# Layer-norm affine moved from ScalarE to VectorE, with one ScalarE Relu per column group

A Trainium2 kernel in raw Bass, reviewed for correctness before it was run.

## The reference

~~~python
import numpy as np
import jax
import jax.numpy as jnp
def _softmax(x, axis=-1):
    return jax.nn.softmax(x, axis=axis)
def _gelu(x):
    return jax.nn.gelu(x, approximate=True)
def _silu(x):
    return jax.nn.silu(x)
def _sigmoid(x):
    return jax.nn.sigmoid(x)
def _layernorm(x, axis=-1, eps=1e-05):
    m = jnp.mean(x, axis=axis, keepdims=True)
    v = jnp.var(x, axis=axis, keepdims=True)
    return (x - m) / jnp.sqrt(v + eps)
def _scatter_add(tgt, idx, src, axis=0):
    return tgt.at[idx].add(src)
def _segment_sum(src, seg, n):
    return jax.ops.segment_sum(src, seg, n)
kernel_name = 'mk_adj_preln_d1_adj_r2_a017d9'
def setup_inputs(seed: int=0):
    np.random.seed(seed)
    _w = jnp.asarray
    def _rec_inputs():
        import jax
        import jax.numpy as jnp
        _gk = jax.random.key(seed)
        x = -0.0002928 + 1 * jax.random.normal(jax.random.fold_in(_gk, 1), (8192, 256), jnp.float32)
        _w = (1.0 + jnp.arange(8192, dtype=jnp.float32)) ** (-0.5)
        _w = _w / _w.mean()
        _pij = jnp.clip(0.000244141 * _w[:, None] * _w[None, :], 0.0, 1.0)
        _a = jax.random.uniform(jax.random.fold_in(_gk, 2), (8192, 8192)) < _pij
        _a = jnp.logical_or(_a, jnp.eye(8192, dtype=bool))
        _af = _a.astype(jnp.float32)
        _af = _af * jax.random.uniform(jax.random.fold_in(_gk, 3), (8192, 8192), jnp.float32, 0.05, 1)
        adj = _af
        return (x, adj)
    x, adj = _rec_inputs()
    def _L0_gnn_setup():
        import jax, jax.numpy as jnp
        import numpy as np
        EPS = 1e-08
        key = jax.random.key(seed)
        k1, k2, k3, k4 = jax.random.split(key, 4)
        N, IN, OUT = (4096, 256, 256)
        x = jax.random.normal(k1, (N, IN), dtype=jnp.float32)
        adj = jax.random.uniform(k2, (N, N), dtype=jnp.float32)
        W = jax.random.normal(k3, (OUT, IN), dtype=jnp.float32) * (1.0 / np.sqrt(IN))
        b = jax.random.normal(k4, (OUT,), dtype=jnp.float32) * 0.01
        return {'x': x, 'adj': adj, 'W': W, 'b': b}
    _L0_gnn_all = _L0_gnn_setup()
    _L0_gnn_in = {k: v for k, v in _L0_gnn_all.items() if k in ('W', 'b')}
    del _L0_gnn_all
    return {'x': x, 'adj': adj, 'L0_gnn_W': _L0_gnn_in['W'], 'L0_gnn_b': _L0_gnn_in['b']}
def reference(x, adj, L0_gnn_W, L0_gnn_b):
    import jax
    import jax.numpy as jnp
    def _L0_gnn_ref(x, adj, W, b):
        import jax, jax.numpy as jnp
        import numpy as np
        EPS = 1e-08
        deg = adj.sum(axis=1)
        dis = (deg + EPS) ** (-0.5)
        a_norm = dis[:, None] * adj * dis[None, :]
        h = a_norm @ x
        return h @ W.T + b
    h = jnp.maximum(_layernorm(x, axis=-1), 0.0)
    x = x + _L0_gnn_ref(h, adj, L0_gnn_W, L0_gnn_b)
    return x
_drawn_inputs = setup_inputs
def setup_inputs(seed=0):
    import zlib
    import numpy as np
    out = dict(_drawn_inputs(seed))
    spreads = {}
    factors = {'L0_gnn_b': 7.393}
    for name, (base, spread) in spreads.items():
        noise = np.random.default_rng([zlib.crc32(name.encode()), seed]).standard_normal(out[name].shape)
        drawn = base * np.exp(spread * noise) if base else spread * noise
        out[name] = jnp.asarray(drawn.astype(out[name].dtype))
    for name, factor in factors.items():
        out[name] = (out[name] * factor).astype(out[name].dtype)
    return out
~~~

## The kernel before

This version passed the check below.

~~~python
from contextlib import ExitStack
import concourse.bass as bass
from concourse import mybir
F32 = mybir.dt.float32
F32R = mybir.dt.float32r
ALU = mybir.AluOpType
ACT = mybir.ActivationFunctionType
AX_X = mybir.AxisListType.X
LN_EPS = 1e-5
DEG_EPS = 1e-8
def gnn_block_kernel(nc, x, adj, W, b, out, part_dram):
    N, FD = x.shape
    T = 128
    B = 32
    Q = T // B
    S = 4
    V = 2
    UC = 1024
    RUN = UC // Q
    M = UC // T
    NC = N // UC
    HC = 2
    G = S * HC
    NQ = N // (S * T)
    QP = NQ // NC
    FH = FD // T
    ONES = 2
    E = 3
    L_UNITS = QP * NC * (NC - 1) // 2 + QP * E
    UNITS = QP * NC * NC
    L_TURNS = NQ
    E_TURN = QP * (E - 1)
    assert QP == 2 and FH == 2 and NC == 8 and M == HC * 4 and NC // 2 == E + 1
    FIRST_M = NC
    D_UNITS = NC + QP * NC * (NC - 1) // 2
    def counted(eng, name, start):
        reg = eng.alloc_register(name)
        eng.reg_mov(reg, start)
        return reg
    adj_rows = adj.rearrange("(r p) c -> p r c", p=T)
    adj_blocks = adj.rearrange("(r i) (c a l) -> a i r c l", i=B, a=Q, l=RUN)
    x_rows = x.rearrange("(r p) f -> p r f", p=T)
    x_cols = x.rearrange("(c a m j) f -> c a j m f", a=Q, m=M, j=B)
    out_rows = out.rearrange("(r p) f -> p r f", p=T)
    with ExitStack() as ctx:
        def sb(name, shape, dt=F32):
            return ctx.enter_context(nc.sbuf_tensor(name, shape, dt))
        def pb(name, shape):
            return ctx.enter_context(nc.psum_tensor(name, shape, F32))
        def sem(name):
            return ctx.enter_context(nc.semaphore(name))
        hs = sb("hs", [T, NC * M, 2 * FD + ONES], F32R)
        mt = sb("mt", [T, S, UC])
        dt_ = sb("dt_", [T, S, UC])
        tt = sb("tt", [T, 2, UC])
        hi = sb("hi", [T, 4, 4 * T], F32R)
        lo = sb("lo", [T, 4, 4 * T], F32R)
        dsum = sb("dsum", [T, QP, S * NC])
        deg = sb("deg", [T, QP, S])
        z = sb("z", [T, Q, QP * S])
        nx = sb("nx", [T, M, FD])
        part = sb("part", [T, S, FD + ONES])
        b_bc = sb("b_bc", [T, FD])
        w_sb = sb("w_sb", [T, FH, FD])
        wT = sb("wT", [T, FH, FD])
        totT = sb("totT", [T, FH, T])
        ident = sb("ident", [T, T])
        same = sb("same", [T, T])
        zeros = sb("zeros", [T, T], F32R)
        stats = sb("stats", [T, M, 6])
        mv = sb("mv", [T, M, 2])
        vare = sb("vare", [T, M])
        rstd = sb("rstd", [T, M])
        shift = sb("shift", [T, M])
        dege = sb("dege", [T, QP * S])
        disq = sb("disq", [T, QP * S])
        mhalf = sb("mhalf", [T, QP * S])
        disx = sb("disx", [T, M])
        dis = sb("dis", [T, NQ * S])
        tot = dt_[:, 0, :].rearrange("p (s f) -> p s f", s=S)
        xb = [dt_[:, v, :].rearrange("p (s f) -> p s f", s=S) for v in (1, 3)]
        res = dt_[:, 2, :].rearrange("p (s f) -> p s f", s=S)
        acc = [pb(f"acc{s}", [T, 512]) for s in range(S)]
        fin_t = pb("fin_t", [T, 512])
        fin_o = pb("fin_o", [T, 512])
        dis_ps = pb("dis_ps", [T, 512])
        m_loaded = [sem(f"m_loaded{v}") for v in range(S // V)]
        p0_loaded = [sem(f"p0_loaded{s}") for s in range(S)]
        d_loaded = [sem(f"d_loaded{s}") for s in range(S)]
        tt_ready = sem("tt_ready")
        hi_ready = sem("hi_ready")
        lo_ready = sem("lo_ready")
        pieces_used = sem("pieces_used")
        p0_summed = sem("p0_summed")
        d_summed = sem("d_summed")
        quad_summed = sem("quad_summed")
        deg_ready = sem("deg_ready")
        dsum_clear = sem("dsum_clear")
        z_ready = sem("z_ready")
        spread_ready = sem("spread_ready")
        dege_ready = sem("dege_ready")
        disq_ready = sem("disq_ready")
        disx_ready = sem("disx_ready")
        dis_ready = sem("dis_ready")
        nx_loaded = sem("nx_loaded")
        stats_done = sem("stats_done")
        mv_done = sem("mv_done")
        vare_ready = sem("vare_ready")
        rstd_ready = sem("rstd_ready")
        shift_ready = sem("shift_ready")
        nx_ready = sem("nx_ready")
        hs_hi = sem("hs_hi")
        hs_ready = sem("hs_ready")
        acc_read = sem("acc_read")
        part_stored = sem("part_stored")
        tot_loaded = sem("tot_loaded")
        tot_used = sem("tot_used")
        totT_ready = sem("totT_ready")
        fin_ready = sem("fin_ready")
        xb_loaded = sem("xb_loaded")
        xb_ready = sem("xb_ready")
        res_ready = sem("res_ready")
        o_ready = sem("o_ready")
        o_stored = sem("o_stored")
        w_loaded = sem("w_loaded")
        b_loaded = sem("b_loaded")
        wT_psum = sem("wT_psum")
        wT_ready = sem("wT_ready")
        ident_ready = sem("ident_ready")
        same_ready = sem("same_ready")
        fills_ready = sem("fills_ready")
        SAME_STEPS = 2 * Q
        FILLS = 5
        block = ctx.enter_context(nc.Block())
        @block.sync
        def _(sp):
            def load_p0(R, c, t, s):
                if t > 0:
                    sp.wait_ge(p0_summed, (t - 1) * S + s + 1)
                sp.dma_start(mt[:, s, :], adj_rows[:, R * S + s, c * UC:(c + 1) * UC]).then_inc(p0_loaded[s], 16)
            def load_m(R, c, u1, v):
                src = [adj_blocks[a, :, bass.ds((R * S + v * V) * Q, V * Q), bass.ds(c, 1), :] for a in range(Q)]
                for a in range(Q):
                    sp.compute_val(src[a].offset * 4)
                if u1 is None:
                    sp.wait_ge(p0_summed, (FIRST_M - 1) * S + (v + 1) * V)
                else:
                    turned = sp.compute_val(u1 * S + (v + 1) * V)
                    sp.wait_ge(tt_ready, turned)
                for a in range(Q):
                    sp.dma_start(mt[a * B:(a + 1) * B, v * V:(v + 1) * V, :].rearrange("i s (b l) -> i (s b) l", b=Q),
                                 src[a].rearrange("i r c l -> i (r c) l")).then_inc(m_loaded[v], 16)
            def load_d(R, c, d1, s):
                src = adj_rows[:, bass.ds(R * S + s, 1), bass.ds(c * UC, UC)]
                sp.compute_val(src.offset * 4)
                if d1 is not None:
                    sp.wait_ge(d_summed, d1 * S + (s + 1))
                sp.dma_start(dt_[:, s:s + 1, :], src).then_inc(d_loaded[s], 16)
            def both(R, i, u1, d1, Rm=None, c=None):
                for v in range(S // V):
                    load_m(R if Rm is None else Rm, i if c is None else c, u1, v)
                    for s in range(v * V, (v + 1) * V):
                        load_d(R, NC - 1 - i, d1, s)
            u_reg = counted(sp, "sp_u", 0)
            d_reg = counted(sp, "sp_d", NC - 1)
            def loop_both(R, first, end):
                with sp.Fori(first, end) as i:
                    both(R, i, sp.snap(u_reg), sp.snap(d_reg))
                    sp.reg_add(u_reg, u_reg, 1)
                    sp.reg_add(d_reg, d_reg, 1)
            def loop_only_d(R, first, end):
                with sp.Fori(first, end) as i:
                    for s in range(S):
                        load_d(R, NC - 1 - i, sp.snap(d_reg), s)
                    sp.reg_add(d_reg, d_reg, 1)
            def loop_only_m(R, first, end):
                with sp.Fori(first, end) as c:
                    for v in range(S // V):
                        load_m(R, c, sp.snap(u_reg), v)
                    sp.reg_add(u_reg, u_reg, 1)
            for R in range(QP):
                for i in range(NC // 2):
                    t = R * (NC // 2) + i
                    for s in range(S):
                        load_d(R, NC - 1 - i, t - 1 if t > 0 else None, s)
                        load_p0(R, i, t, s)
            both(QP, 0, None, NC - 1)
            sp.reg_add(d_reg, d_reg, 1)
            loop_only_d(QP, 1, NC - 1)
            loop_both(QP + 1, 0, 1)
            loop_only_d(QP + 1, 1, NC - 1)
            with sp.Fori(0, QP) as h:
                loop_both(QP * 2 + h, 0, 2)
                loop_only_d(QP * 2 + h, 2, NC - 2)
            with sp.Fori(0, QP) as h:
                loop_both(E * QP + h, 0, E)
                with sp.Fori(0, NC - 2 * E) as c:
                    both(E * QP + h, c + E, sp.snap(u_reg), sp.snap(d_reg), Rm=h, c=c)
                    sp.reg_add(u_reg, u_reg, 1)
                    sp.reg_add(d_reg, d_reg, 1)
                loop_only_m(h, NC - 2 * E, E)
            with sp.Fori(0, QP) as h:
                loop_both(NC // 2 * QP + h, 0, NC // 2)
            with sp.Fori(NC // 2 + 1, NC) as P:
                with sp.Fori(0, QP) as h:
                    loop_both(P * QP + h, 0, NC - P)
                    loop_only_m(P * QP + h, NC - P, P)
            for v in range(S // V):
                load_m(0, E, L_UNITS - 1, v)
            sp.reg_mov(u_reg, L_UNITS)
            loop_only_m(0, E + 1, NC)
            loop_only_m(1, E, NC)
            with sp.Fori(1, NC) as P:
                with sp.Fori(0, QP) as h:
                    loop_only_m(P * QP + h, P, NC)
        @block.tensor
        def _(pe):
            def products(u, c, k, sums):
                s, half = k // HC, k % HC
                end = 2 * FD + (ONES if sums else 0)
                pe.wait_ge(lo_ready, u * G + (k + 1))
                for j in range(4):
                    tile = bass.ds(c * M + (half * 4 + j), 1)
                    for piece, cols in ((hi, (0, FD)), (hi, (FD, end)), (lo, (FD, end))):
                        last = pe.matmul(acc[s][:, 0:cols[1] - cols[0]], piece[:, k % 4, j * T:(j + 1) * T],
                                         hs[:, tile, cols[0]:cols[1]], start=False, stop=True, skip_group_check=True)
                last.then_inc(pieces_used, 1)
            def clear(turn, s):
                if not (isinstance(turn, int) and turn == 0):
                    pe.wait_ge(acc_read, (turn - 1) * S + (s + 1))
                pe.matmul(acc[s][:, 0:2], zeros[:, :], zeros[:, 0:2], start=True, stop=True, skip_group_check=True)
            def spread(P):
                pe.wait_ge(z_ready, (P + 1) * Q)
                pe.matmul(dis_ps[:, 0:QP * S * Q], same[:, :], z[:, :, :], start=True, stop=True
                          ).then_inc(spread_ready, 1)
            def turn_total(n, s):
                pe.wait_ge(acc_read, (n + L_TURNS) * S + (s + 1))
                for f in range(FH):
                    last = pe.transpose(fin_t[:, f * T:(f + 1) * T], tot[:, s, f * T:(f + 1) * T], ident[:, :])
                last.then_inc(tot_used, 1)
            def times_w(n, s):
                pe.wait_ge(totT_ready, n * S + (s + 1))
                for f in range(FH):
                    last = pe.matmul(fin_o[:, 0:FD], totT[:, f, :], wT[:, f, :], start=(f == 0), stop=(f == FH - 1))
                last.then_inc(fin_ready, 1)
            def unit(u, c, turn=None, finish=None, spreads=None, new_h=False, sums=False):
                if new_h:
                    pe.wait_ge(hs_ready, (c + 1) * M)
                for k in range(G):
                    if turn is not None and k % HC == 0:
                        clear(turn, k // HC)
                    products(u, c, k, sums)
                    if spreads is not None and k == 2:
                        spread(spreads)
                    if finish is not None:
                        if 2 <= k <= 5:
                            times_w(finish, k - 2)
                        if 1 <= k <= 4:
                            turn_total(finish, k - 1)
            pe.wait_ge(ident_ready, 2)
            pe.wait_ge(same_ready, SAME_STEPS)
            pe.wait_ge(fills_ready, FILLS)
            pe.wait_ge(w_loaded, 16)
            for f in range(FH):
                for o in range(FH):
                    last = pe.transpose(fin_t[:, (f * FH + o) * T:(f * FH + o + 1) * T],
                                        w_sb[:, o, f * T:(f + 1) * T], ident[:, :])
            last.then_inc(wT_psum, 1)
            pe.wait_ge(wT_ready, 1)
            spread(0)
            for h in range(QP):
                unit(h, 0, turn=h, new_h=True, sums=True)
            u_reg = counted(pe, "pe_u", QP)
            def next_unit(c, **kw):
                unit(pe.snap(u_reg), c, **kw)
                pe.reg_add(u_reg, u_reg, 1)
            def loop_units(first, end, **kw):
                with pe.Fori(first, end) as c:
                    next_unit(c, **kw)
            for h in range(QP):
                next_unit(0, turn=QP + h, spreads=1 if h == 0 else None, sums=True)
                next_unit(1, new_h=True, sums=True)
            for h in range(QP):
                next_unit(0, turn=E_TURN + 2 * h, spreads=E - 1 if h == 0 else None, sums=True)
                loop_units(1, E, new_h=True, sums=True)
                next_unit(0, turn=E_TURN + 2 * h + 1, sums=True)
                loop_units(1, E, sums=True)
            with pe.Fori(E + 1, NC) as P:
                for h in range(QP):
                    next_unit(0, turn=P * QP + h, spreads=P - 1 if h == 0 else None, sums=True)
                    loop_units(1, P, new_h=True, sums=True)
            unit(L_UNITS, E, turn=L_TURNS, spreads=NC - 1)
            pe.reg_mov(u_reg, L_UNITS + 1)
            loop_units(E + 1, NC, new_h=True)
            next_unit(E, turn=L_TURNS + 1, finish=0)
            loop_units(E + 1, NC)
            with pe.Fori(1, NC - 1) as P:
                for h in range(QP):
                    next_unit(P, turn=P * QP + (h + L_TURNS), finish=P * QP + (h - 1))
                    loop_units(P + 1, NC)
            for h in range(QP):
                R = NQ - QP + h
                unit(UNITS - QP + h, NC - 1, turn=L_TURNS + R, finish=R - 1)
            for s in range(S):
                turn_total(NQ - 1, s)
                times_w(NQ - 1, s)
        @block.scalar
        def _(act):
            def upper(u, k):
                g = u * G + k
                s, half = k // HC, k % HC
                if half == 0:
                    act.wait_ge(tt_ready, u * S + (s + 1))
                if not (isinstance(u, int) and u == 0 and k < 4):
                    act.wait_ge(pieces_used, g - 3)
                nc.scalar.activation(hi[:, k % 4, :], tt[:, s % 2, half * 4 * T:(half + 1) * 4 * T], ACT.Copy
                                     ).then_inc(hi_ready, 1)
            def sum_d(h, i, d, s):
                act.wait_ge(d_loaded[s], (d + 1) * 16)
                at = bass.ds(s * NC + (NC - 1) - i, 1)
                nc.scalar.activation(dt_[:, s, :], dt_[:, s, :], ACT.Copy, accum_out=dsum[:, h, at]
                                     ).then_inc(d_summed, 1)
            def normalise(P):
                act.wait_ge(shift_ready, P + 1)
                for m in range(M):
                    last = nc.scalar.activation(nx[:, m, :], nx[:, m, :], ACT.Relu, bias=shift[:, m:m + 1],
                                                scale=rstd[:, m:m + 1])
                last.then_inc(nx_ready, 1)
            def hs_upper(P, m):
                if m == 0:
                    act.wait_ge(disx_ready, (P + 1) * Q)
                    act.wait_ge(nx_ready, P + 1)
                nc.scalar.activation(hs[:, bass.ds(P * M + m, 1), FD:2 * FD], nx[:, m:m + 1, :], ACT.Copy,
                                     scale=disx[:, m:m + 1]).then_inc(hs_hi, 1)
            def copy_total(n, s):
                act.wait_ge(tot_used, n * S + (s + 1))
                nc.scalar.activation(totT[:, :, :], fin_t[:, 0:FD], ACT.Copy).then_inc(totT_ready, 1)
            def scale_rows(n, s):
                act.wait_ge(fin_ready, n * S + (s + 1))
                if s == 0 and not (isinstance(n, int) and n == 0):
                    act.wait_ge(o_ready, n)
                nc.scalar.activation(res[:, s, :], fin_o[:, 0:FD], ACT.Copy, scale=dis[:, bass.ds(n * S + s, 1)]
                                     ).then_inc(res_ready, 1)
            def spill(turn, u, s, taken):
                if s == 0 and not (isinstance(turn, int) and turn == 0):
                    act.wait_ge(part_stored, turn * 16)
                    act.wait_ge(deg_ready, taken)
                act.wait_ge(pieces_used, u * G + HC * (s + 1))
                nc.scalar.activation(part[:, s, :], acc[s][:, 0:FD + ONES], ACT.Copy).then_inc(acc_read, 1)
            READ_AT = [0, 0, 2, 4]
            HS_AFTER = {6: (0, 1, 2), 7: range(3, M)}
            def unit(u, h=None, i=None, d=None, spills=None, taken=None, finish=None, builds=None,
                     norms=None):
                for k in range(G):
                    if spills is not None:
                        for s in range(S):
                            if READ_AT[s] == k:
                                spill(spills, u - 1, s, spills if taken is None else taken)
                    upper(u, k)
                    if builds is not None:
                        for m in HS_AFTER.get(k, ()):
                            hs_upper(builds, m)
                    if finish is not None and 3 <= k <= 6:
                        if k > 3:
                            scale_rows(finish, k - 4)
                        copy_total(finish, k - 3)
                    if finish is not None and k == 7:
                        scale_rows(finish, S - 1)
                    if k % HC == HC - 1:
                        s = k // HC
                        if d is not None:
                            sum_d(h, i, d, s)
                if norms is not None:
                    normalise(norms)
            u_reg = counted(act, "act_u", QP)
            d_reg = counted(act, "act_d", NC)
            def next_both(h, i, u=None, **kw):
                unit(act.snap(u_reg) if u is None else u, h=h, i=i, d=act.snap(d_reg), **kw)
                if u is None:
                    act.reg_add(u_reg, u_reg, 1)
                act.reg_add(d_reg, d_reg, 1)
            def loop_both(h, first, end):
                with act.Fori(first, end) as i:
                    next_both(h, i)
            def loop_only_d(h, first, end):
                with act.Fori(first, end) as i:
                    for s in range(S):
                        sum_d(h, i, act.snap(d_reg), s)
                    act.reg_add(d_reg, d_reg, 1)
            def loop_only_m(first, end):
                with act.Fori(first, end) as _:
                    unit(act.snap(u_reg))
                    act.reg_add(u_reg, u_reg, 1)
            def sums_free(R):
                act.wait_ge(dsum_clear, R - 1)
            def start_quad(P, h):
                after_e = isinstance(P, int) and P == E + 1 and h == 0
                next_both(h, 0, spills=P * QP + (h - 1), taken=P * QP + (h - 1 - QP) + (1 if after_e else 0),
                          builds=P - 1 if h == 0 else None, norms=P if h == 1 else None)
            act.wait_ge(fills_ready, FILLS)
            for h in range(QP):
                for i in range(NC // 2):
                    for s in range(S):
                        sum_d(h, i, h * (NC // 2) + i, s)
                if h == 0:
                    normalise(0)
                    act.wait_ge(wT_psum, 1)
                    nc.scalar.activation(wT[:, :, :], fin_t[:, :], ACT.Copy).then_inc(wT_ready, 1)
            for m in range(M):
                hs_upper(0, m)
            for h in range(QP):
                sums_free(QP + h)
                next_both(h, 0, u=h, spills=0 if h else None, norms=1 if h == 1 else None)
                loop_only_d(h, 1, NC - 1)
            for h in range(QP):
                sums_free(2 * QP + h)
                next_both(h, 0, spills=QP + h - 1, builds=1 if h == 0 else None, norms=2 if h == 1 else None)
                next_both(h, 1)
                loop_only_d(h, 2, NC - 2)
            for h in range(QP):
                sums_free(E * QP + h)
                next_both(h, 0, spills=E_TURN + 2 * h - 1, builds=E - 1 if h == 0 else None,
                          norms=E if h == 1 else None)
                loop_both(h, 1, E)
                next_both(h, E, spills=E_TURN + 2 * h, taken=E_TURN + h)
                next_both(h, E + 1)
                loop_only_m(2, E)
            P = NC // 2
            for h in range(QP):
                sums_free(P * QP + h)
                start_quad(P, h)
                loop_both(h, 1, P)
            with act.Fori(NC // 2 + 1, NC - 1) as P:
                for h in range(QP):
                    sums_free(P * QP + h)
                    start_quad(P, h)
                    loop_both(h, 1, NC - P)
                    loop_only_m(NC - P, P)
            P = NC - 1
            for h in range(QP):
                sums_free(P * QP + h)
                start_quad(P, h)
                loop_only_m(1, P)
            unit(L_UNITS, spills=L_TURNS - 1, taken=L_TURNS - 1 - QP, builds=NC - 1)
            act.reg_mov(u_reg, L_UNITS + 1)
            def next_unit(**kw):
                unit(act.snap(u_reg), **kw)
                act.reg_add(u_reg, u_reg, 1)
            loop_only_m(E + 1, NC)
            next_unit(finish=0)
            loop_only_m(E + 1, NC)
            with act.Fori(1, NC - 1) as P:
                for h in range(QP):
                    next_unit(finish=P * QP + (h - 1))
                    loop_only_m(P + 1, NC)
            for h in range(QP):
                unit(UNITS - QP + h, finish=NQ - QP + h - 1)
            for s in range(S):
                copy_total(NQ - 1, s)
                scale_rows(NQ - 1, s)
        @block.vector
        def _(dve):
            def turn_slot(u, s):
                if s % V == 0:
                    dve.wait_ge(m_loaded[s // V], (u + 1) * (16 * Q))
                nc.vector.transpose(tt[:, s % 2, :].rearrange("p (m b i) -> p b m i", m=M, b=Q),
                                    mt[:, s, :].rearrange("p (b m j) -> p b m j", b=Q, m=M)).then_inc(tt_ready, 1)
            def lower(u, k):
                s, half = k // HC, k % HC
                dve.wait_ge(hi_ready, u * G + (k + 1))
                nc.vector.tensor_tensor(lo[:, k % 4, :], tt[:, s % 2, half * 4 * T:(half + 1) * 4 * T],
                                        hi[:, k % 4, :].bitcast(F32), ALU.subtract).then_inc(lo_ready, 1)
            def add_sums(turn, R, h):
                dve.wait_ge(acc_read, (turn + 1) * S)
                dve.wait_ge(quad_summed, R + 1)
                nc.vector.tensor_tensor(deg[:, h, :], deg[:, h, :], part[:, :, FD], ALU.add).then_inc(deg_ready, 1)
            def full(n, u, s):
                dve.wait_ge(tot_loaded, (n + 1) * 16)
                dve.wait_ge(pieces_used, u * G + HC * (s + 1))
                nc.vector.tensor_tensor(tot[:, s, :], tot[:, s, :], acc[s][:, 0:FD], ALU.add).then_inc(acc_read, 1)
            def quad_sums(P, h, d):
                if not (isinstance(P, int) and P == 0):
                    dve.wait_ge(dege_ready, P)
                dve.wait_ge(d_summed, d * S)
                nc.vector.tensor_reduce(deg[:, h, :], dsum[:, h, :].rearrange("p (s c) -> p s c", c=NC),
                                        AX_X, ALU.add).then_inc(quad_summed, 1)
                dve.wait_ge(quad_summed, P * QP + (h + 1))
                nc.vector.memset(dsum[:, h, :], 0.0).then_inc(dsum_clear, 1)
            def deg_eps(P):
                if isinstance(P, int) and P == 0:
                    dve.wait_ge(quad_summed, QP)
                else:
                    dve.wait_ge(deg_ready, P * QP)
                nc.vector.tensor_scalar(dege[:, :], deg[:, :, :].rearrange("p h s -> p (h s)"), DEG_EPS, None, ALU.add
                                        ).then_inc(dege_ready, 1)
            def fill_z(P):
                if not (isinstance(P, int) and P == 0):
                    dve.wait_ge(spread_ready, P)
                dve.wait_ge(disq_ready, P + 1)
                for b_ in range(Q):
                    p = slice(b_ * B, (b_ + 1) * B)
                    nc.vector.tensor_copy(z[p, b_, :], disq[p, :]).then_inc(z_ready, 1)
                nc.vector.tensor_copy(dis[:, bass.ds(P * (QP * S), QP * S)], disq[:, :]).then_inc(dis_ready, 1)
            def x_stats(P, ms):
                for m in ms:
                    if m == 0:
                        dve.wait_ge(nx_loaded, (P + 1) * (16 * Q))
                    nc.vector.bn_stats(stats[:, m, :], nx[:, m, :]).then_inc(stats_done, 1)
            def x_aggr(P):
                for m in range(M):
                    nc.vector.bn_aggr(mv[:, m, :], stats[:, m, :]).then_inc(mv_done, 1)
            def x_var(P):
                dve.wait_ge(mv_done, (P + 1) * M)
                nc.vector.tensor_scalar(vare[:, :], mv[:, :, 1], LN_EPS, None, ALU.add).then_inc(vare_ready, 1)
            def x_shift(P):
                dve.wait_ge(rstd_ready, P + 1)
                nc.vector.scalar_tensor_tensor(out=shift[:, :], in0=mv[:, :, 0], scalar=-1.0, in1=rstd[:, :],
                                               op0=ALU.mult, op1=ALU.mult).then_inc(shift_ready, 1)
            def place_dis(P):
                dve.wait_ge(spread_ready, P + 1)
                for a in range(Q):
                    p = slice(a * B, (a + 1) * B)
                    nc.vector.tensor_copy(disx[p, :].rearrange("p (r b) -> p r b", b=Q),
                                          dis_ps[p, 0:Q * QP * S].rearrange("p (b r) -> p r b", b=Q)
                                          [:, a * HC:(a + 1) * HC, :]).then_inc(disx_ready, 1)
            def hs_lower(P, ms):
                for m in ms:
                    dve.wait_ge(hs_hi, P * M + (m + 1))
                    tile = bass.ds(P * M + m, 1)
                    nc.vector.scalar_tensor_tensor(out=hs[:, tile, 0:FD], in0=nx[:, m:m + 1, :],
                                                   scalar=disx[:, m:m + 1], in1=hs[:, tile, FD:2 * FD].bitcast(F32),
                                                   op0=ALU.mult, op1=ALU.subtract).then_inc(hs_ready, 1)
            READ_AT = [0, 1, 2, 4]
            HS_AFTER = {6: (0, 1, 2), 7: range(3, M)}
            def unit(u, h=None, spills=None, R=None, finish=None, builds=None, norms=None, ends=False):
                for k in range(G):
                    if k in READ_AT:
                        s = READ_AT.index(k)
                        if finish is not None:
                            full(finish, u - 1, s)
                    if norms is not None and k == 3:
                        dve.wait_ge(stats_done, (norms + 1) * M)
                    if spills is not None and k == 4:
                        add_sums(spills, R, h)
                    if builds is not None:
                        if k == 4:
                            deg_eps(builds)
                        if k == 5:
                            fill_z(builds)
                        if k == 6:
                            place_dis(builds)
                    lower(u, k)
                    if norms is not None and k == 6:
                        x_shift(norms)
                    if k % HC == 0 and not (ends and k + HC == G):
                        if not (isinstance(u, int) and u == 0 and k == 0):
                            dve.wait_ge(lo_ready, u * G + k)
                        turn_slot(u, k // HC + 1) if k + HC < G else turn_slot(u + 1, 0)
                    if norms is not None:
                        if k < 3:
                            x_stats(norms, range(k * 3, min((k + 1) * 3, M)))
                        if k == 3:
                            x_aggr(norms)
                        if k == 4:
                            x_var(norms)
                    if builds is not None:
                        hs_lower(builds, HS_AFTER.get(k, ()))
            u_reg = counted(dve, "dve_u", QP)
            d_reg = counted(dve, "dve_d", NC + QP * sum(NC - P for P in range(1, NC // 2 + 1)))
            def next_unit(**kw):
                unit(dve.snap(u_reg), **kw)
                dve.reg_add(u_reg, u_reg, 1)
            def loop_units(first, end):
                with dve.Fori(first, end) as _:
                    next_unit()
            dve.wait_ge(fills_ready, FILLS)
            for h in range(QP):
                for i in range(NC // 2):
                    for s in range(S):
                        t = h * (NC // 2) + i
                        dve.wait_ge(p0_loaded[s], (t + 1) * 16)
                        nc.vector.tensor_reduce(dsum[:, h, s * NC + i:s * NC + i + 1], mt[:, s, :], AX_X, ALU.add
                                                ).then_inc(p0_summed, 1)
                if h == 0:
                    x_stats(0, range(M))
                    dve.wait_ge(stats_done, M)
                    x_aggr(0)
                    x_var(0)
                    x_shift(0)
                dve.wait_ge(p0_summed, (h + 1) * (NC // 2) * S)
                quad_sums(0, h, (h + 1) * (NC // 2))
            deg_eps(0)
            fill_z(0)
            place_dis(0)
            hs_lower(0, range(M))
            turn_slot(0, 0)
            for h in range(QP):
                unit(h, h=0, spills=0 if h else None, R=QP, norms=1 if h else None)
                quad_sums(1, h, NC + (NC - 1) * (h + 1))
            for h in range(QP):
                next_unit(h=1 - h, spills=QP + h - 1, R=2 * QP + h - 1, builds=1 if h == 0 else None,
                          norms=2 if h == 1 else None)
                next_unit()
                quad_sums(2, h, NC + QP * (NC - 1) + (h + 1) * (NC - 2))
            for h in range(QP):
                if h == 0:
                    next_unit(h=1, spills=E_TURN - 1, R=E * QP - 1, builds=E - 1)
                else:
                    next_unit(norms=E)
                loop_units(1, E)
                next_unit()
                loop_units(1, E)
                quad_sums(E, h, NC + QP * (NC - 1 + NC - 2) + (h + 1) * (NC - E))
                add_sums(E_TURN + 2 * h, E * QP + h, h)
            first = NC // 2
            for h in range(QP):
                next_unit(builds=E) if h == 0 else next_unit(h=0, spills=first * QP, R=first * QP, norms=first)
                loop_units(1, first)
                quad_sums(first, h, NC + QP * (NC - 1 + NC - 2 + NC - E) + (h + 1) * (NC - first))
            with dve.Fori(first + 1, NC) as P:
                for h in range(QP):
                    next_unit(h=1 - h, spills=P * QP + (h - 1), R=P * QP + (h - 1), builds=P - 1 if h == 0 else None,
                              norms=P if h == 1 else None)
                    loop_units(1, P)
                    with dve.Fori(P, NC) as i:
                        dve.reg_add(d_reg, d_reg, 1)
                    quad_sums(P, h, dve.snap(d_reg))
            unit(L_UNITS, h=1, spills=L_TURNS - 1, R=NQ - 1, builds=NC - 1)
            dve.reg_mov(u_reg, L_UNITS + 1)
            loop_units(E + 1, NC)
            dve.wait_ge(dis_ready, NC)
            next_unit(finish=0)
            loop_units(E + 1, NC)
            with dve.Fori(1, NC - 1) as P:
                for h in range(QP):
                    next_unit(finish=P * QP + (h - 1))
                    loop_units(P + 1, NC)
            for h in range(QP):
                unit(UNITS - QP + h, finish=NQ - QP + h - 1, ends=(h == QP - 1))
            for s in range(S):
                full(NQ - 1, UNITS - 1, s)
        @block.gpsimd
        def _(pool):
            def load_nx(P):
                if not (isinstance(P, int) and P == 0):
                    pool.wait_ge(hs_ready, P * M)
                for a in range(Q):
                    pool.dma_start(nx[a * B:(a + 1) * B, :, :],
                                   x_cols[bass.ds(P, 1), a].rearrange("c j m f -> (c j) m f")
                                   ).then_inc(nx_loaded, 16)
            def power_var(P):
                pool.wait_ge(vare_ready, P + 1)
                nc.gpsimd.tensor_tensor(rstd[:, :], vare[:, :], mhalf[:, 0:M], ALU.pow).then_inc(rstd_ready, 1)
            def power_deg(P):
                pool.wait_ge(dege_ready, P + 1)
                nc.gpsimd.tensor_tensor(disq[:, :], dege[:, :], mhalf[:, :], ALU.pow).then_inc(disq_ready, 1)
            def store_part(turn, R):
                pool.wait_ge(acc_read, turn * S + S)
                pool.dma_start(part_dram[:, bass.ds(R * S, S), :], part[:, :, 0:FD]).then_inc(part_stored, 16)
            def load_tot(n):
                if not (isinstance(n, int) and n == 0):
                    pool.wait_ge(tot_used, n * S)
                pool.dma_start(tot, part_dram[:, bass.ds(n * S, S), :]).then_inc(tot_loaded, 16)
            def load_xb(n, v):
                if not (isinstance(n, int) and n < 2):
                    pool.wait_ge(o_stored, (n - 1) * 16)
                pool.dma_start(xb[v], x_rows[:, bass.ds(n * S, S), :]).then_inc(xb_loaded, 16)
            def add_bias(n, v):
                pool.wait_ge(xb_loaded, (n + 1) * 16)
                bias = b_bc[:, :].rearrange("p (s f) -> p s f", s=1).to_broadcast([T, S, FD])
                nc.gpsimd.tensor_tensor(xb[v], xb[v], bias, ALU.add).then_inc(xb_ready, 1)
            def output(n, v):
                pool.wait_ge(xb_ready, n + 1)
                pool.wait_ge(res_ready, n * S + S)
                nc.gpsimd.tensor_tensor(xb[v], xb[v], res, ALU.add).then_inc(o_ready, 1)
                pool.wait_ge(o_ready, n + 1)
                if isinstance(n, int):
                    rows = n * S
                else:
                    pool.reg_add(out_reg, out_reg, S)
                    rows = pool.snap(out_reg, min_val=S, max_val=(NQ - 2) * S)
                pool.dma_start(out_rows[:, bass.ds(rows, S), :], xb[v]).then_inc(o_stored, 16)
            load_nx(0)
            pool.dma_start(w_sb[:, :, :], W.rearrange("(q p) f -> p q f", p=T)).then_inc(w_loaded, 16)
            pool.dma_start(b_bc[:, :], b.partition_broadcast(T)).then_inc(b_loaded, 16)
            nc.gpsimd.memset(z[:, :, :], 0.0).then_inc(fills_ready, 1)
            nc.gpsimd.memset(hs[:, :, 2 * FD:2 * FD + ONES].bitcast(F32), 1.0).then_inc(fills_ready, 1)
            nc.gpsimd.memset(dsum[:, :, :], 0.0).then_inc(fills_ready, 1)
            nc.gpsimd.memset(mhalf[:, :], -0.5).then_inc(fills_ready, 1)
            nc.gpsimd.memset(zeros[:, :].bitcast(F32), 0.0).then_inc(fills_ready, 1)
            nc.gpsimd.memset(ident[:, :], 0.0).then_inc(ident_ready, 1)
            nc.gpsimd.memset(same[:, :], 0.0).then_inc(same_ready, 1)
            pool.wait_ge(ident_ready, 1)
            nc.gpsimd.affine_select(out=ident[:, :], in_=ident[:, :], compare_op=ALU.not_equal, fill=1.0, base=0,
                                    pattern=[[-1, T]], channel_multiplier=1).then_inc(ident_ready, 1)
            for n, off in enumerate(range(-(Q - 1), Q)):
                pool.wait_ge(same_ready, n + 1)
                nc.gpsimd.affine_select(out=same[:, :], in_=same[:, :], compare_op=ALU.not_equal, fill=1.0,
                                        base=off * B, pattern=[[-1, T]], channel_multiplier=1
                                        ).then_inc(same_ready, 1)
            pool.wait_ge(fills_ready, FILLS)
            power_var(0)
            power_deg(0)
            load_nx(1)
            power_var(1)
            store_part(0, QP)
            power_deg(1)
            store_part(1, QP + 1)
            load_nx(2)
            power_var(2)
            store_part(2, QP + 2)
            power_deg(E - 1)
            store_part(E_TURN - 1, E * QP - 1)
            load_nx(E)
            store_part(E_TURN, E * QP)
            power_var(E)
            store_part(E_TURN + 1, 0)
            store_part(E_TURN + 2, E * QP + 1)
            power_deg(E)
            store_part(E_TURN + 3, 1)
            load_nx(E + 1)
            power_var(E + 1)
            store_part(E_TURN + 4, (E + 1) * QP)
            with pool.Fori(E + 2, NC) as P:
                power_deg(P - 1)
                store_part(P * QP - 1, P * QP - 1)
                load_nx(P)
                power_var(P)
                store_part(P * QP, P * QP)
            power_deg(NC - 1)
            store_part(NQ - 1, NQ - 1)
            pool.wait_ge(part_stored, 16 * L_TURNS)
            pool.wait_ge(b_loaded, 16)
            pool.wait_ge(d_summed, D_UNITS * S)
            load_tot(0)
            load_xb(0, 0)
            add_bias(0, 0)
            load_tot(1)
            load_xb(1, 1)
            output(0, 0)
            add_bias(1, 1)
            out_reg = counted(pool, "pool_out", 0)
            with pool.Fori(1, NQ // 2) as w:
                for v in range(2):
                    load_tot(w * 2 + v)
                    load_xb(w * 2 + v, v)
                    output(w * 2 + (v - 1), 1 - v)
                    add_bias(w * 2 + v, v)
            output(NQ - 1, 1)
            pool.wait_ge(o_stored, 16 * NQ)
_INS = ["x", "adj", "L0_gnn_W", "L0_gnn_b"]
def kernel(**inputs):
    import numpy as _np
    import concourse.bacc as _bacc
    from concourse import mybir as _mybir
    from concourse.bass_utils import run_bass_kernel_spmd as _run
    nc = _bacc.Bacc("TRN2", target_bir_lowering=False, num_devices=1)
    arrays, args = {}, []
    for name in _INS:
        a = _np.ascontiguousarray(inputs[name])
        arrays[f"in_{name}_dram"] = a
        args.append(nc.dram_tensor(f"in_{name}_dram", a.shape, _mybir.dt.from_np(a.dtype), kind="ExternalInput").ap())
    shape = inputs["x"].shape
    out = nc.dram_tensor("out_0_dram", shape, _mybir.dt.float32, kind="ExternalOutput").ap()
    part = nc.dram_tensor("part_dram", (128, shape[0] // 128, shape[1]), _mybir.dt.float32, kind="Internal").ap()
    gnn_block_kernel(nc, *args, out, part)
    r = _run(nc, [arrays], core_ids=[0])
    return r.results[0]["out_0_dram"]
~~~

## The change

The layer norm of each 1024-row group of x used eight ScalarE activations, each with its own bias and scale column, fed by a VectorE `shift` computation. The new version drops `shift` and lets VectorE apply `(x - mean) * rstd` in place with one `tensor_scalar` per row block. ScalarE then runs a single Relu over the whole `nx` tile. The bn_stats work is spread over four steps of the unit instead of three, and aggregation moves one step later.

~~~diff
--- before.py
+++ after.py
@@ -70,9 +70,8 @@
         stats = sb("stats", [T, M, 6])
         mv = sb("mv", [T, M, 2])
         vare = sb("vare", [T, M])
         rstd = sb("rstd", [T, M])
-        shift = sb("shift", [T, M])
         dege = sb("dege", [T, QP * S])
         disq = sb("disq", [T, QP * S])
         mhalf = sb("mhalf", [T, QP * S])
         disx = sb("disx", [T, M])
@@ -106,9 +105,9 @@
         stats_done = sem("stats_done")
         mv_done = sem("mv_done")
         vare_ready = sem("vare_ready")
         rstd_ready = sem("rstd_ready")
-        shift_ready = sem("shift_ready")
+        nx_scaled = sem("nx_scaled")
         nx_ready = sem("nx_ready")
         hs_hi = sem("hs_hi")
         hs_ready = sem("hs_ready")
         acc_read = sem("acc_read")
@@ -319,14 +318,11 @@
                 act.wait_ge(d_loaded[s], (d + 1) * 16)
                 at = bass.ds(s * NC + (NC - 1) - i, 1)
                 nc.scalar.activation(dt_[:, s, :], dt_[:, s, :], ACT.Copy, accum_out=dsum[:, h, at]
                                      ).then_inc(d_summed, 1)
-            def normalise(P):
-                act.wait_ge(shift_ready, P + 1)
-                for m in range(M):
-                    last = nc.scalar.activation(nx[:, m, :], nx[:, m, :], ACT.Relu, bias=shift[:, m:m + 1],
-                                                scale=rstd[:, m:m + 1])
-                last.then_inc(nx_ready, 1)
+            def relu(P):
+                act.wait_ge(nx_scaled, (P + 1) * M)
+                nc.scalar.activation(nx[:, :, :], nx[:, :, :], ACT.Relu).then_inc(nx_ready, 1)
             def hs_upper(P, m):
                 if m == 0:
                     act.wait_ge(disx_ready, (P + 1) * Q)
                     act.wait_ge(nx_ready, P + 1)
@@ -370,9 +366,9 @@
                         s = k // HC
                         if d is not None:
                             sum_d(h, i, d, s)
                 if norms is not None:
-                    normalise(norms)
+                    relu(norms)
             u_reg = counted(act, "act_u", QP)
             d_reg = counted(act, "act_d", NC)
             def next_both(h, i, u=None, **kw):
                 unit(act.snap(u_reg) if u is None else u, h=h, i=i, d=act.snap(d_reg), **kw)
@@ -402,9 +398,9 @@
                 for i in range(NC // 2):
                     for s in range(S):
                         sum_d(h, i, h * (NC // 2) + i, s)
                 if h == 0:
-                    normalise(0)
+                    relu(0)
                     act.wait_ge(wT_psum, 1)
                     nc.scalar.activation(wT[:, :, :], fin_t[:, :], ACT.Copy).then_inc(wT_ready, 1)
             for m in range(M):
                 hs_upper(0, m)
@@ -511,12 +507,14 @@
                     nc.vector.bn_aggr(mv[:, m, :], stats[:, m, :]).then_inc(mv_done, 1)
             def x_var(P):
                 dve.wait_ge(mv_done, (P + 1) * M)
                 nc.vector.tensor_scalar(vare[:, :], mv[:, :, 1], LN_EPS, None, ALU.add).then_inc(vare_ready, 1)
-            def x_shift(P):
-                dve.wait_ge(rstd_ready, P + 1)
-                nc.vector.scalar_tensor_tensor(out=shift[:, :], in0=mv[:, :, 0], scalar=-1.0, in1=rstd[:, :],
-                                               op0=ALU.mult, op1=ALU.mult).then_inc(shift_ready, 1)
+            def x_scale(P, ms):
+                for m in ms:
+                    if m == 0:
+                        dve.wait_ge(rstd_ready, P + 1)
+                    nc.vector.tensor_scalar(nx[:, m, :], nx[:, m, :], mv[:, m, 0:1], rstd[:, m:m + 1],
+                                            ALU.subtract, ALU.mult).then_inc(nx_scaled, 1)
             def place_dis(P):
                 dve.wait_ge(spread_ready, P + 1)
                 for a in range(Q):
                     p = slice(a * B, (a + 1) * B)
@@ -537,9 +535,9 @@
                     if k in READ_AT:
                         s = READ_AT.index(k)
                         if finish is not None:
                             full(finish, u - 1, s)
-                    if norms is not None and k == 3:
+                    if norms is not None and k == 4:
                         dve.wait_ge(stats_done, (norms + 1) * M)
                     if spills is not None and k == 4:
                         add_sums(spills, R, h)
                     if builds is not None:
@@ -550,19 +548,18 @@
                         if k == 6:
                             place_dis(builds)
                     lower(u, k)
                     if norms is not None and k == 6:
-                        x_shift(norms)
+                        x_scale(norms, range(M))
                     if k % HC == 0 and not (ends and k + HC == G):
                         if not (isinstance(u, int) and u == 0 and k == 0):
                             dve.wait_ge(lo_ready, u * G + k)
                         turn_slot(u, k // HC + 1) if k + HC < G else turn_slot(u + 1, 0)
                     if norms is not None:
-                        if k < 3:
-                            x_stats(norms, range(k * 3, min((k + 1) * 3, M)))
-                        if k == 3:
+                        if k < 4:
+                            x_stats(norms, range(k * M // 4, (k + 1) * M // 4))
+                        if k == 4:
                             x_aggr(norms)
-                        if k == 4:
                             x_var(norms)
                     if builds is not None:
                         hs_lower(builds, HS_AFTER.get(k, ()))
             u_reg = counted(dve, "dve_u", QP)
@@ -585,9 +582,9 @@
                     x_stats(0, range(M))
                     dve.wait_ge(stats_done, M)
                     x_aggr(0)
                     x_var(0)
-                    x_shift(0)
+                    x_scale(0, range(M))
                 dve.wait_ge(p0_summed, (h + 1) * (NC // 2) * S)
                 quad_sums(0, h, (h + 1) * (NC // 2))
             deg_eps(0)
             fill_z(0)
~~~

## The check

The check is the build for the chip, then a run in the instruction-level simulator with its race detector on. The run must end, and the outputs must be finite and agree with the reference within bounds. The ways it can end:

A. it passes
B. a data race: two accesses to the same memory (SBUF, PSUM or DRAM) that nothing orders, a PSUM bank conflict among them
C. a semaphore race: a wait that different increments can meet, or an increment or clear that is not ordered with a wait and can change what the wait sees
D. deadlock or hang: instructions wait on each other for ever, whether the build finds the cycle, the simulator stops, or the run times out
E. NaN or inf turns up in an output or on the way
F. wrong values: finite, but they differ from the reference by more than the check allows
G. a read of memory that was never written or still holds another tile's data, or an access out of bounds
H. the build refuses the kernel: no space, an operand or instruction that the hardware rules do not allow, or a check of the builder such as low-precision accumulation
I. the chip stops the program with an error

## The review, before the run

**`nx`, the tile with a new writer.** The order is now DMA, bn_stats, `x_scale`, Relu, `hs_upper`, `hs_lower`, next DMA.
- DMA to VectorE: `x_stats` waits `nx_loaded` at `(P + 1) * (16 * Q)`, the full count of four DMAs.
- bn_stats reads against the in-place write: `dve.wait_ge(stats_done, (norms + 1) * M)` stands at k == 4, and `x_scale` runs at k == 6. The last bn_stats is issued at k == 3, so all are covered. For P = 0 the explicit `dve.wait_ge(stats_done, M)` remains.
- `x_scale` to Relu: eight increments per P on `nx_scaled`, all from VectorE, against `(P + 1) * M`. The Relu covers all of `nx`, and every block has been scaled by then.
- Relu to `hs_upper`: `nx_ready` is incremented once per P and waited on at `P + 1`.
- `hs_lower` reads `nx` after `hs_hi`, which follows the Relu on ScalarE.
- `load_nx(P)` waits `hs_ready` at `P * M`, which follows every reader.

**`mv`, `stats`, `vare`, `rstd`.**
- `x_scale` reads `mv` after `x_var` has waited on `mv_done` for all eight blocks.
- `rstd` is read only after `rstd_ready` reaches P + 1.
- Its next overwrite is `power_var(P + 1)`, gated by `vare_ready`. The chain `nx_scaled`, `nx_ready`, `hs_hi`, `hs_ready`, `nx_loaded` places completion of `x_scale(P)` before `x_stats(P + 1)`. The same chain protects `mv` from the next `x_aggr`.
- `stats` is rewritten only after `mv_done`, and `vare` only after the previous `rstd_ready` wait.

**Split of the statistics.** With M = 8, `range(k * M // 4, (k + 1) * M // 4)` gives 0–1, 2–3, 4–5 and 6–7 for k = 0 to 3. No block is missed or repeated. `x_aggr` and `x_var` both sit at k == 4 in the right order, and `x_var` waits for its own `mv_done` count.

**Trips.** VectorE has norms 0, 1, 2, E = 3, 4 and then 5 to 7 from `Fori(first + 1, NC)`. ScalarE has 0, 1, 2, 3, 4, then 5 and 6 in its loop and 7 written out. Both place norms in the first unit of h == 1. `nx_scaled` ends at 64 and the last wait is 64.

**Deadlock, the place that deserves the least trust.**
- `x_scale` blocks VectorE at k == 6 on Pool, exactly where `x_shift` did, and `vare_ready` is still produced at k == 4. Pool's program order is unchanged.
- ScalarE waits on `nx_scaled` only after `upper(u, 7)`. VectorE needs only `hi_ready` for k = 6 to reach `x_scale`, so there is no cycle.
- At start-up VectorE waits for `power_var(0)`. That depends on Pool's own fills and on `vare_ready`, which is already issued.

**Operands.**
- `mv[:, m, 0:1]` and `rstd[:, m:m + 1]` are both fp32 [128, 1] scalars; the Trainium skill's VectorE page requires two pointer scalars to share a dtype, and they do.
- All operands start at partition 0. Output and input coincide exactly, so the two-port mode's partial-overlap hazard does not arise.
- The Relu now uses the default zero bias instead of an AP. That is an ordinary activation form and a new reliance on the builder.
- No reference to `shift`, `shift_ready`, `normalise` or `x_shift` is left.
- SBUF use falls by 32 bytes per partition. The semaphore count is unchanged.

**Numerics.** `(x - mean) * rstd` is at least as accurate as `x * rstd - mean * rstd`. Subtract followed by mult takes the scalars in the right order, and Relu follows the affine as in the reference.

**Unchanged.** PSUM banks, accumulation flags, `hi`/`lo`/`tt` rotation, and output staging are untouched.

Chances: A 93%, B 2%, C 1%, D 1%, E 0.5%, F 1%, G 0.5%, H 1%, I 0%.

Forecast: A

## The result

The version passed the check.

## Which parts matter

Each of these was run through the same check:

- the change without its part at lines 74 to 74 (from `shift = sb("shift", [T, M])`) of the kernel before: passed the check

## Why

The change passed as printed. The run that kept line 74, `shift = sb("shift", [T, M])`, passed too. The freed 32 bytes per partition are therefore not needed, and an unused tile does no harm. That run says nothing about ordering; the code decides the rest.

**In-place write after bn_stats.** `x_scale` overwrites `nx`, which `bn_stats` has just read on the same engine. The last statistics are issued at the end of k == 3. `dve.wait_ge(stats_done, (norms + 1) * M)` stands at the start of k == 4, and `x_scale` follows at k == 6. Every read has completed before the first write. For group 0, `dve.wait_ge(stats_done, M)` does the same.

**The moved wait.** The statistics now fill k = 0 to 3, two blocks each. At the start of k == 3 only six of the eight have been issued. Had the wait stayed at `k == 3`, VectorE would have waited for `norms * 8 + 8` with `norms * 8 + 6` issued. The last two increments come later in VectorE's own code, so it would have hung (not run). Moving the wait and `x_aggr` together to k == 4, where `x_var` already stands, keeps the order.

**`nx` between VectorE and ScalarE.** Each group adds eight increments to `nx_scaled`, all from VectorE, and `relu` waits for `(P + 1) * M`. The Relu covers the whole tile, so a smaller count would let it read blocks still being scaled, a data race (not run). Its `nx_ready` increment sits on the one instruction, and `hs_upper` waits for `P + 1`. Both engines place the step once per group, at h == 1 for groups 1 to 7. The count ends at 64, and the last wait is for 64.

**Reuse of `mv`, `rstd` and `vare`.** The affine now reads `mv` and `rstd` on VectorE.
- `x_aggr` of the next group writes `mv` only after VectorE has waited on `hs_hi`. That increment follows `nx_ready`, which follows all eight `nx_scaled`.
- Pool rewrites `rstd` only after the next `vare_ready`, which VectorE issues later still.
- `vare` is rewritten after `dve.wait_ge(rstd_ready, P + 1)`, which `x_scale` kept from `x_shift`. Dropping it would have left VectorE's read of `rstd` unordered with Pool's write (not run).

**Progress.** In VectorE's order `x_var` at k == 4 precedes the `rstd_ready` wait at k == 6. Pool's `power_var` needs only that `vare_ready` and Pool's earlier work, which is unchanged. For groups 1 to 7 ScalarE waits on `nx_scaled` after `upper(u, 7)`, while what VectorE needs from ScalarE to reach `x_scale` is issued before that wait: `hi_ready` through k == 6 and, in units that add sums, `acc_read`. For group 0 ScalarE waits after its first `NC // 2` rounds of `sum_d`, and the loads that lead VectorE to `x_scale(0)` need no later round. Neither waits for something placed behind the other's wait.

**Values.** `ALU.subtract, ALU.mult` with scalars `mv[:, m, 0:1]` and `rstd[:, m:m + 1]` gives `(x - mean) * rstd`. Relu follows, as in the reference. Swapping the scalars or the operations would give wrong values (not run). The pass also shows that the builder accepts a Relu without a bias operand.

The evidence does not settle which of the waits are redundant, whether the error shrank, or whether the kernel became faster. No time or error figure is shown.

## On a chip

No chip run is shown, so speed and contention stay open. The Trainium skill's SBUF page says a fp32 `tensor_scalar` from SBUF to SBUF can take a two-port mode that locks GpSimd out of the shared ports and delays descriptor writing for Pool-issued DMAs. By that page and the code, `x_scale` may stall Pool's work, which is a matter of time rather than of order, since the semaphores still hold.

## The review in hindsight

The forecast was right. The deciding step was following `nx` through all its writers and readers and finding a counted wait at each hand-over. Particularly useful were the observation that "The last bn_stats is issued at k == 3, so all are covered" and the count that "`nx_scaled` ends at 64 and the last wait is 64".

The deadlock section chose the right place and closed it by program order: `vare_ready` is produced at k == 4, before the wait at k == 6, and ScalarE's new wait comes after `upper(u, 7)`. Its "needs only `hi_ready`" leaves out `acc_read` in units that add sums, which ScalarE also issues before that wait.

Its operand section named the Relu's default bias as a new reliance on the builder, and the pass answers it. Its remark that SBUF use falls is correct, and the run with the old allocation kept shows that this space decided nothing.

One statement goes beyond the evidence: the new form being "at least as accurate" was not measured. The pass shows only agreement within the bounds.

## What to carry to other kernels

When work moves to another engine and becomes in-place, list every earlier reader of the tile and find the completed wait between it and the new write, including readers on the same engine. The Trainium skill's VectorE page says its pipeline drain does not make a same-engine read-after-write safe. When a producer is spread over more steps, recount how many increments have been issued at each wait, and move the wait with the last producer. When one instruction replaces several and covers the whole tile, its wait must cover every block.
